# A change to a kernel

A Trainium2 kernel in raw Bass. Each change is traced through the code before it is run; then its result is given, and at the end why.

## The inputs

The reference program's inputs, by name, type and shape:

~~~text
L0_attn_x: float32 [8, 1024, 256]
L0_attn_Wq: float32 [256, 128]
L0_attn_Wk: float32 [256, 128]
L0_attn_Wv: float32 [256, 256]
L0_attn_Wg: float32 [256, 256]
L0_attn_Wgk1: float32 [256, 16]
L0_attn_Wgk2: float32 [16, 128]
L0_attn_bgk2: float32 [128]
L0_attn_Wout: float32 [256, 256]
L0_attn_rms_w: float32 [64]
L0_ffn_ln1_w: float32 [256]
L0_ffn_ln2_w: float32 [256]
L0_ffn_wq: float32 [256, 256]
L0_ffn_wk: float32 [256, 256]
L0_ffn_wv: float32 [256, 256]
L0_ffn_wo: float32 [256, 256]
L0_ffn_gate_w: float32 [8, 256]
L0_ffn_w1: float32 [8, 512, 256]
L0_ffn_w2: float32 [8, 256, 512]
L0_ffn_w3: float32 [8, 512, 256]
~~~

## The kernel

This version passes the check below. Parts that the changes do not touch are left out, as marked.

~~~python
from contextlib import ExitStack
import concourse.bass as bass
from concourse import mybir
def stage_semaphore(nc, stage, name):
    sem = nc.alloc_semaphore(name)
    stage.semaphores.append(sem)
    return sem
class Stage(ExitStack):
    def __init__(self, nc):
        super().__init__()
        self.nc, self.semaphores = nc, []
    def __exit__(self, *error):
# ... lines 13 to 17 left out
def gla_and_projections(nc, ctx, x, Wq, Wk, Wv, Wg, Wgk1, Wgk2, bgk2, Wout, rms_w,
                        ln1_w, wq, wk, wv, x1y_d, qk_d, v_d, n_batches=8):
    P, D, T = 128, 256, 4
    HT = P * T
    C = 32
# ... lines 23 to 26 left out
    ALU, ACT, AX = mybir.AluOpType, mybir.ActivationFunctionType, mybir.AxisListType
    def sb(name, shape, dt=f32):
        return ctx.enter_context(nc.sbuf_tensor("a_" + name, shape, dt))
# ... lines 30 to 36 left out
    ident, ones = sb("ident", [P, P]), sb("ones", [P, P])
# ... lines 38 to 54 left out
    S = sb("S", [P, NC + 1, DV])
# ... lines 56 to 67 left out
    hi, lo = sb("hi", [P, 4, HT], f32r), sb("lo", [P, 4, HT], f32r)
# ... lines 69 to 72 left out
    names = ("w_in", "consts0", "consts", "filled", "wT_ps", "wT_done", "x_in0", "x_in1", "st_done", "mv_done", "rstd_done",
# ... lines 74 to 78 left out
             "qk2_ps", "hi_done", "lo_done", "v2_ps", "v_done", "rstd_eps", "rs_eps", "roots_eps", "stored", "store_free", "zero",
# ... lines 80 to 95 left out
    def _(sp):
# ... lines 97 to 109 left out
        def body(n, half, b, b_next, more, more2):
# ... lines 111 to 114 left out
            for which in (0, 1):
                sp.wait_ge(s["lo_done"], n * 4 + (3, 5)[which])
                for part, buf in ((0, hi), (1, lo)):
# ... lines 118 to 127 left out
    def _(act):
# ... lines 129 to 169 left out
        def body(n, half, b, b_next, more, more2):
# ... lines 171 to 188 left out
            for j in range(4):
                act.wait_ge(s["qk2_ps"], n * 4 + (j + 1))
                A.copy(hi[:, j], p_g[:, j]).then_inc(s["hi_done"], 1)
# ... lines 192 to 200 left out
    def _(dve):
        V_ = nc.vector
# ... lines 203 to 221 left out
        def normalise(f, r):
            dve.wait_ge(s["rstd_done"], f + 1)
            for t in range(T):
                last = V_.tensor_scalar(xn[:, t], xin[:, r, t], mv[:, t, 0:1], rstd[:, t:t + 1], ALU.subtract, ALU.mult)
# ... lines 226 to 230 left out
        def running_sums(f):
# ... lines 232 to 235 left out
            V_.tensor_scalar(zm[:], zm[:], 1.0 / 16.0, -3.0, ALU.mult, ALU.max).then_inc(s["g1"], 1)
            dve.wait_ge(s["g1"], f + 1)
            V_.tensor_tensor_scan(cum[:], keep[:], zm[:], 0.0, ALU.mult, ALU.add).then_inc(s["cum_done"], 1)
# ... lines 239 to 244 left out
        def decayed(f):
# ... lines 246 to 248 left out
            V_.tensor_tensor(kt[:], k_s[:], e_out[:], ALU.mult)
            last = V_.tensor_tensor(qt[:], q_s[:], e_in[:], ALU.mult)
# ... lines 251 to 256 left out
        def states(f, half, chunks):
            dve.wait_ge(s["inc_ps"], f + 1)
            for c in chunks:
# ... lines 260 to 266 left out
                V_.scalar_tensor_tensor(S[:, c + 1], S[:, c], decay[:, c:c + 1], p_f[:, c % 4, (c // 4) * DV:(c // 4 + 1) * DV],
                                        ALU.mult, ALU.add).then_inc(s["S_step"], 1)
# ... lines 269 to 274 left out
        for j in range(3):
            dve.wait_ge(s["wT_ps"], j + 1)
# ... lines 277 to 303 left out
        def body(n, half, b, b_next, more, more2):
# ... lines 305 to 308 left out
            V_.reduce_sum(ss[:], o2[:].rearrange("p t (h v) -> p (t h) v", h=H), AX.X).then_inc(s["ss_done"], 1)
# ... lines 310 to 314 left out
            V_.tensor_tensor(ov, ov, rs[:].rearrange("p (a o) -> p a o", o=1).to_broadcast([P, T * H, DV]), ALU.mult).then_inc(s["on_done"], 1)
            dve.wait_ge(s["on_done"], n1)
            V_.tensor_tensor(o_s[:], o_s[:], G[half][:], ALU.mult).then_inc(s["og_done"], 1)
# ... lines 318 to 335 left out
            for t in range(T):
                last = V_.tensor_scalar(xr[:, t], x1y[:, t, 0], mvb[:, t, 0:1], roots[:, 1, t:t + 1], ALU.subtract, ALU.mult)
# ... lines 338 to 340 left out
            for k in range(2):
                dve.wait_ge(s["xrT_done"], n * 2 + (k + 1))
                V_.scalar_tensor_tensor(xrTl[:, k], p_g[:, 2 + k], ln1w_s[:, k:k + 1], xrT[:, k].bitcast(f32), ALU.mult, ALU.subtract).then_inc(s["xrTl_done"], 1)
# ... lines 344 to 347 left out
            for j in (0, 1):
                dve.wait_ge(s["hi_done"], n * 4 + (j + 1))
                V_.tensor_tensor(lo[:, j], p_g[:, j], hi[:, j].bitcast(f32), ALU.subtract).then_inc(s["lo_done"], 1)
            if more2:
                normalise(n + 2, half)
            for j in (2, 3):
                dve.wait_ge(s["hi_done"], n * 4 + (j + 1))
                V_.tensor_tensor(lo[:, j], p_g[:, j], hi[:, j].bitcast(f32), ALU.subtract).then_inc(s["lo_done"], 1)
            for t in range(T):
                last = V_.tensor_scalar(x1y[:, t, 1], x1y[:, t, 0], mvb[:, t, 0:1], roots[:, 0, t:t + 1], ALU.subtract, ALU.mult)
# ... lines 358 to 362 left out
    def _(pool):
        g = nc.gpsimd
        g.memset(ident[:], 0.0)
# ... lines 366 to 368 left out
        g.affine_select(out=ident[:], in_=ident[:], compare_op=ALU.not_equal, fill=1.0, base=0, pattern=[[-1, P]], channel_multiplier=1)
        m4 = mask[:].rearrange("p (t c j) -> p t c j", c=4, j=C)
        g.affine_select(out=m4, in_=m4, compare_op=ALU.is_ge, fill=0.0, base=0, pattern=[[0, T], [-C, 4], [0, C]], channel_multiplier=1).then_inc(s["zero"], 1)
        pool.wait_ge(s["zero"], 2)
        g.affine_select(out=m4, in_=m4, compare_op=ALU.is_ge, fill=0.0, base=0, pattern=[[0, T], [C, 4], [1, C]], channel_multiplier=-1).then_inc(s["consts0"], 1)
# ... lines 374 to 383 left out
        def hats(f):
# ... lines 385 to 387 left out
            g.tensor_tensor(kh[:], k_s[:], e_tail[:], ALU.mult).then_inc(s["hats"], 1)
            pool.wait_ge(s["exps"], f + 1)
            g.tensor_tensor(qh[:], q_s[:], e_cum[:], ALU.mult).then_inc(s["hats"], 1)
# ... lines 391 to 393 left out
        def body(n, half, b, b_next, more, more2):
# ... lines 395 to 400 left out
            g.tensor_scalar(roots[:, 1], mvb[:, :, 1], 1.0 + EPS, EPS * EPS, ALU.mult, ALU.add).then_inc(s["roots_eps"], 1)
# ... lines 402 to 407 left out
    def _(pe):
        mm, tr = nc.tensor.matmul, nc.tensor.transpose
        pe.wait_ge(s["w_in"], 14 * 16)
        pe.wait_ge(s["consts"], 1)
        for j in range(3):
            for k in range(2):
                for m in range(2):
                    last = tr(p_g[:, j, k * D + m * P:k * D + (m + 1) * P], w_raw[:, j, m, k * P:(k + 1) * P], ident[:])
            last.then_inc(s["wT_ps"], 1)
        pe.wait_ge(s["wT_done"], 3)
        for k in range(2):
            last = tr(p_g[0:16, 3, k * P:(k + 1) * P], Wgk1_s[:, k, :], ident[:])
        last.then_inc(s["gk_ps"], 1)
        pe.wait_ge(s["gk1T_done"], 1)
        for k in range(2):
            last = mm(p_g[:, 3, k * P:(k + 1) * P], Wgk1T[:, k * P:(k + 1) * P], Wgk2_s[:], start=True, stop=True)
        last.then_inc(s["gk_ps"], 1)
        pe.wait_ge(s["front_done"], 1)
        def product(out, wide, x, w, low_ready=None):
            terms = [(0, 0, 0), (0, 0, 1), (0, 1, 0), (0, 1, 1), (1, 0, 0), (1, 0, 1)]
            for i, (px, pw, k) in enumerate(terms):
# ... lines 429 to 431 left out
                last = mm(out, a, b, start=(i == 0), stop=(i == 5))
            return last
        def transposes(dst, src, done, each=False):
            for k in range(2):
                for t in range(T):
                    last = tr(dst[:, k, t * P:(t + 1) * P], src[:, t, k * P:(k + 1) * P], ident[:])
# ... lines 438 to 452 left out
        def key_transposes(f):
            pe.wait_ge(s["vg_taken"], f * T + 1)
            pe.wait_ge(s["hats"], f * 2 + 1)
            for t in range(T):
                last = tr(p_f[:, 3, t * P:(t + 1) * P], kh[:, t * P:(t + 1) * P], ident[:])
            last.then_inc(s["khT_ps"], 1)
        def chunks(f):
# ... lines 460 to 462 left out
            for t in range(T):
                at = slice(t * P, (t + 1) * P)
                for h in range(H):
                    rows = slice(h * DK, (h + 1) * DK)
                    last = mm(p_f[:, h, at], kt[rows, at], qt[rows, at], start=True, stop=True)
                    if t == T - 1:
                        last.then_inc(s["AT_ps"], 1)
            for c in range(4):
                pe.wait_ge(s["AT_done"], f * T + (c + 1))
                pe.sem_inc(s["pe_turn"], 1)
                for t in range(T):
                    for h in range(H):
                        rows = slice(c * C, (c + 1) * C)
                        last = mm(p_f[h * DK:(h + 1) * DK, c, t * DV:(t + 1) * DV], khat[rows, t, h * DK:(h + 1) * DK],
# ... lines 477 to 482 left out
        def body(n, half, b, b_next, more, more2):
# ... lines 484 to 489 left out
            for t in range(T):
                bank, at = t // 2, (t % 2) * D
                for c in range(4):
                    mm(p_g[c * C:(c + 1) * C, bank, at:at + D], qh[:, t * P + c * C:t * P + (c + 1) * C], Sbd[:, t * 4 + c, :],
                       start=True, stop=False, skip_group_check=True)
                for h in range(H):
                    last = mm(p_g[:, bank, at + h * DV:at + (h + 1) * DV], AT[:, h, t * P:(t + 1) * P], V[:, t, h * DV:(h + 1) * DV],
                              start=False, stop=True, skip_group_check=True)
# ... lines 498 to 504 left out
            for t in range(T):
                bank, at = t // 2, (t % 2) * D
                for k in range(2):
                    last = mm(p_g[:, bank, at:at + D], ogT[:, k, t * P:(t + 1) * P], Wout_s[:, k, :], start=(k == 0), stop=(k == 1))
# ... lines 509 to 527 left out
def softmax_attention(nc, ctx, qk_d, v_d, o_d, rd_d, x1y_d, wo, gate_w, ln2_w, ahead, n_batches=8):
    P, N, KT = 128, 1024, 8
    R = 64
    RING = 4
# ... lines 532 to 537 left out
    ALU, ACT, AX = mybir.AluOpType, mybir.ActivationFunctionType, mybir.AxisListType
    SCALE = 0.25
    def sb(name, shape, dt=f32):
        return ctx.enter_context(nc.sbuf_tensor("b_" + name, shape, dt))
    def sem(name):
        return stage_semaphore(nc, ctx, "b_" + name)
    qst = [sb(f"qst{r}", [P, N], f32r) for r in range(RING)]
    kst = [sb(f"kst{r}", [P, N], f32r) for r in range(RING)]
    vst = [sb(f"vst{r}", [P, KT, 2, 32]) for r in range(RING)]
    ones, zrow = sb("ones", [2, N]), sb("zrow", [2, N])
    ident = sb("ident", [P, P])
# ... lines 549 to 560 left out
    names = ("q_zero", "k_zero", "ident0", "id", *(f"rows{r}" for r in range(RING)), "m_ps", "m_red", "hi_done", "hl_done", "mT_ps",
             "e_ps", "e_done", "pv_done", "oT_done", "o_stored", "o_free", "o_last", "ahead_w", "ahead_o", "ahead_id0", "ahead_id", "ahead_n", "ahead_k", "ahead_f", "den_in", "den_rec", "den_hi", "den_done", "den_out",
             *(f"q_in{r}" for r in range(RING)), *(f"m_in{r}" for r in range(RING)), "start")
# ... lines 564 to 577 left out
    def pairs(eng, body):
        for pair in range(PAIRS):
            body(pair, pair // RING, pair % RING, pair < PAIRS - 1, pair < PAIRS - 2, pair < PAIRS - 3)
    block = ctx.enter_context(nc.Block())
    @block.sync
    def _(sp):
# ... lines 584 to 599 left out
        for r in range(RING):
# ... lines 601 to 622 left out
        def body(pair, i, r, more1, more, more3):
            if more3:
                sp.wait_ge(s["pv_done"], pair * KT + 2)
                load(pair + 3, (r + 3) % RING)
            if more1:
                maxima((r + 1) % 2, (r + 1) % RING, pair * SLOTS + (NEG_AT + 4))
# ... lines 629 to 672 left out
    def _(pool):
        g = nc.gpsimd
        for r in range(RING):
            g.memset(qst[r][:].bitcast(f32), 0.0).then_inc(s["q_zero"], 1)
        g.memset(ident[:], 0.0).then_inc(s["ident0"], 1)
        pool.wait_ge(s["ident0"], 1)
        g.affine_select(out=ident[:], in_=ident[:], compare_op=ALU.not_equal, fill=1.0, base=0, pattern=[[-1, P]], channel_multiplier=1).then_inc(s["id"], 1)
        g.memset(ahead.ident[:], 0.0).then_inc(s["ahead_id0"], 1)
        g.iota(head_i[:], [[1, 16], [0, 16]], base=0, channel_multiplier=-1).then_inc(s["ahead_n"], 1)
        pool.wait_ge(s["ahead_id0"], 1)
        g.affine_select(out=ahead.ident[:], in_=ahead.ident[:], compare_op=ALU.not_equal, fill=1.0, base=0, pattern=[[-1, P]], channel_multiplier=1).then_inc(s["ahead_id"], 1)
        pool.wait_ge(s["ahead_id"], 1)
        def split(pair, half):
# ... lines 686 to 688 left out
            g.tensor_copy(hl[:, :, 0], mxq[half][:]).then_inc(s["hi_done"], 1)
            pool.wait_ge(s["hi_done"], pair + 1)
# ... lines 691 to 704 left out
    def _(dve):
        V_ = nc.vector
        V_.memset(ones[:], 1.0)
        V_.memset(zrow[:], 0.0)
        for r in range(RING):
            V_.memset(kst[r][:].bitcast(f32), 0.0).then_inc(s["k_zero"], 1)
        V_.memset(vst[RING - 1][:], 1.0)
# ... lines 712 to 724 left out
        def reduce(pair, half, j):
# ... lines 726 to 729 left out
            V_.reduce_max(mxq[half][:, h, qt:qt + 1], p_m[j % 2][:], AX.X).then_inc(s["m_red"], 1)
# ... lines 731 to 741 left out
    def _(pe):
        mm, tr = nc.tensor.matmul, nc.tensor.transpose
        pe.wait_ge(s["id"], 1)
        pe.wait_ge(s["start"], 1)
        def max_half(pair, r, half):
# ... lines 747 to 750 left out
            mm(p_m[j % 2][:, kh * 512:(kh + 1) * 512], qst[r][rows(h), qt * P:(qt + 1) * P], kst[r][rows(h), kh * 512:(kh + 1) * 512], start=True, stop=True).then_inc(s["m_ps"], 1)
        def max_transpose(pair, bank):
            pe.wait_ge(s["hl_done"], pair + 2)
            tr(p_e[bank][0:32, 0:P], hl[:].rearrange("p h k c -> p (h k c)").bitcast(f32), ident[:]).then_inc(s["mT_ps"], 1)
        def loaded(r, i):
            pe.wait_ge(s[f"q_in{r}"], i * (16 * LOADS) + 16 * LOADS)
        def values(step, part):
# ... lines 758 to 763 left out
            for h in range(2):
                for a in range(2):
                    last = mm(p_o[32 * (2 * h + a):32 * (2 * h + a) + 32, at:at + 256], vst[step // KT % RING][:, step % KT, h, :],
                              probs[(2 * step + h) % BUFS][:, a * 512 + at:a * 512 + at + 256], start=(step % KT == 0 and part == 0), stop=(step % KT == KT - 1), skip_group_check=True)
            if part == 1:
                last.then_inc(s["pv_done"], 1)
        def max_next(half):
            pair, r = half // 32, half // 32 % RING
            if half % 32 == 0:
                loaded(r, pair // RING)
                if pair < RING:
# ... lines 775 to 780 left out
        for part in range(2):
            for g in range(4):
                mm(p_o[32 * g:32 * g + 32, part * 256:part * 256 + 256], vst[RING - 1][:, 0, 0, :], probs[BUFS - 2][:, 0:256], start=(part == 0), stop=False, skip_group_check=True)
        def body(pair, i, r, more1, more, more3):
            pe.wait_ge(s[f"m_in{r}"], i * 32 + 32)
            def scores(e):
                kt, h, a, u = e // 4, e % 4 // 2, e % 2, slot(e) if more1 else e
                pe.wait_ge(s["e_done"], pair * SLOTS + (u + 1))
                mm(p_e[u % EB][:], kst[r][rows(h), kt * P:(kt + 1) * P], qst[r][rows(h), a * 512:(a + 1) * 512], start=True, stop=True).then_inc(s["e_ps"], 1)
# ... lines 790 to 815 left out
class ProjectionTiles:
    def __init__(self, nc, ctx, ident):
        P, D, HT = 128, 256, 512
        f32, f32r = mybir.dt.float32, mybir.dt.float32r
        def sb(name, shape, dt=f32):
            return ctx.enter_context(nc.sbuf_tensor("c_" + name, shape, dt))
        self.wo_raw, self.gw_raw, self.ln2 = sb("wo_raw", [P, 2, D]), sb("gw_raw", [8, D]), sb("ln2", [P, 2])
        self.ident, self.heads = ident, sb("heads", [32, 2, P], f32r)
# ... lines 824 to 831 left out
def output_projection_and_gate(nc, ctx, ahead, o_d, rd_d, x1y_d, out_d, xg_d, ones_r, lower_r, slots, counts, w1, w3, w2, raw, n_batches=8):
    P, D, T, NE = 128, 256, 4, 8
    HT = P * T
    EPS = 1e-5
    f32, f32r = mybir.dt.float32, mybir.dt.float32r
    ALU, ACT, AX = mybir.AluOpType, mybir.ActivationFunctionType, mybir.AxisListType
    def sb(name, shape, dt=f32):
        return ctx.enter_context(nc.sbuf_tensor("c_" + name, shape, dt))
    wo_raw, gw_raw, ln2, ident, heads, oin, rd, xy = ahead.wo_raw, ahead.gw_raw, ahead.ln2, ahead.ident, ahead.heads, ahead.oin, ahead.rd, ahead.xy
# ... lines 841 to 849 left out
    NT = 2 * n_batches * T
    REGION = NT * P
    C = 2 * T
    i32 = mybir.dt.int32
    whole, lower = sb("whole", [P, P]), sb("lower", [P, P])
    expert_i, expert = sb("expert_i", [P, NE], i32), sb("expert", [P, NE])
    within = sb("within", [P, NE, C + 1])
    chosen = sb("chosen", [P, T, 2])
    hot, cum = [sb(f"hot{r}", [P, NE, C + 1], f32r) for r in range(2)], [sb(f"cum{r}", [P, NE, C + 1], f32r) for r in range(2)]
# ... lines 859 to 863 left out
    names = ("lower_done", "iota_done", "start_done", "raw_in", "chosen_done", "hot_done", "cum_done", "slot_ps", "where_done", "slot_done", "wT_ps", "wT_done", "in0", "in1", "sums_in", "sums_rec", "sums_hi", "sums_done", "sums_out", "rd_ps",  "oin0", "oin1", "rd0", "rd1", "in_free", "oT_done", "h_ps", "h_done", "ms_done", "ms_eps",
# ... lines 865 to 875 left out
    def _(sp):
# ... lines 877 to 895 left out
        for j, src in enumerate((w1[0].rearrange("(a p) d -> p a d", p=P), w3[0].rearrange("(a p) d -> p a d", p=P), w2[0].rearrange("(a p) i -> p a i", p=P))):
            sp.dma_start(raw[j][:].rearrange("p (a d) -> p a d", a=src.shape[1]), src).then_inc(s["raw_in"], 16)
        sp.wait_ge(s["raw_in"], 48)
    @block.gpsimd
    def _(pool):
# ... lines 901 to 904 left out
        g.iota(expert_i[:], [[1, NE]], base=0, channel_multiplier=0).then_inc(s["iota_done"], 1)
# ... lines 906 to 957 left out
    def _(dve):
        V_ = nc.vector
        for n, c in (("in_free", 2), ("ms_done", 1)):
            dve.sem_inc(s[n], c)
        def normalised(n, half, b, before):
# ... lines 963 to 967 left out
            V_.tensor_tensor(oT[half][:], oin[half][:], p1[:], ALU.mult).then_inc(s["oT_done"], 1)
        V_.memset(whole[:], 1.0)
        normalised(0, 0, 0, False)
        dve.wait_ge(s["wT_ps"], 1)
# ... lines 972 to 995 left out
        def count(n):
# ... lines 997 to 1002 left out
            V_.tensor_tensor(hot[r][:, :, 1:], chosen[:].rearrange("p t (k o) -> p o (t k)", o=1).to_broadcast([P, NE, C]),
                             expert[:].rearrange("p (e o) -> p e o", o=1).to_broadcast([P, NE, C]), ALU.is_equal).then_inc(s["hot_done"], 1)
            dve.wait_ge(s["hot_done"], 2 * n + 2)
            V_.tensor_tensor_scan(cum[r][:].rearrange("p e c -> p (e c)"), within[:].rearrange("p e c -> p (e c)"), hot[r][:].bitcast(f32).rearrange("p e c -> p (e c)"), 0.0, ALU.mult, ALU.add).then_inc(s["cum_done"], 1)
            dve.wait_ge(s["cum_done"], n + 1)
            if n + 1 < N:
                V_.tensor_copy(hot[1 - r][:, :, 0], cum[r][:, :, C].bitcast(f32)).then_inc(s["hot_done"], 1)
            else:
                V_.tensor_copy(counts[:], cum[r][:, :, C].bitcast(f32)).then_inc(s["hot_done"], 1)
        def place(n):
            r = n % 2
            dve.wait_ge(s["slot_ps"], n + 1)
            V_.tensor_tensor(where[:], p5[:], hot[r][:, :, 1:].bitcast(f32), ALU.mult).then_inc(s["where_done"], 1)
            dve.wait_ge(s["where_done"], n + 1)
            V_.reduce_sum(slots[:, n * C:(n + 1) * C], where[:].rearrange("p e c -> p c e"), AX.X).then_inc(s["slot_done"], 1)
        def shares(n):
# ... lines 1019 to 1023 left out
            V_.tensor_tensor(xg[n % 3][:, :, D + 1], ed[:], xg[n % 3][:, :, D], ALU.mult).then_inc(s["share_done"], 1)
        dve.wait_ge(s["lower_done"], 1)
        V_.tensor_copy(ones_r[:], whole[:])
# ... lines 1027 to 1029 left out
        V_.tensor_scalar(hot[0][:, :, 0], expert[:], float(REGION // P), None, ALU.mult).then_inc(s["start_done"], 1)
        dve.sem_inc(s["hot_done"], 1)
        def body(n, half, b, b_next, before, after):
# ... lines 1033 to 1058 left out
            for t in range(T):
                i = V_.tensor_scalar(xg[n % 3][:, t, 0:D], h[:, t], r_s[:, t:t + 1], None, ALU.mult)
            i.then_inc(s["xg_done"], 1)
        halves(dve, body)
        place(N - 2)
        choose(N - 1)
        count(N - 1)
        place(N - 1)
        shares(N - 1)
    @block.tensor
    def _(pe):
        mm, tr = nc.tensor.matmul, nc.tensor.transpose
        def spread(n, half, b):
            if b > 0:
                pe.wait_ge(s[f"rd{half}"], b * 32)
            if n > 0:
                pe.wait_ge(s["oT_done"], n)
            for k in range(2):
                i = mm(p1[:, k, :], heads[:, k], rd[half][:], start=True, stop=True)
            i.then_inc(s["rd_ps"], 1)
        spread(0, 0, 0)
        for k in range(2):
            for m in range(2):
                tr(p2[:, 0, k * D + m * P:k * D + (m + 1) * P], wo_raw[:, m, k * P:(k + 1) * P], ident[:])
            i = tr(p2[:, 1, k * NE:(k + 1) * NE], gw_raw[:, k * P:(k + 1) * P], ident[0:NE, 0:NE])
        i.then_inc(s["wT_ps"], 1)
        spread(1, 1, 0)
        pe.wait_ge(s["wT_done"], 1)
        def router_transposes(n, half):
            pe.wait_ge(s["xg_done"], n + 1)
            for t in range(T):
                for k in range(2):
                    i = tr(p3[:, k, t * P:(t + 1) * P], xg[n % 3][:, t, k * P:(k + 1) * P], ident[:])
            i.then_inc(s["xgT_ps"], 1)
        def router(n):
            pe.wait_ge(s["xgT_done"], n + 1)
            for t in range(T):
                for k in range(2):
                    i = mm(p4[:, t, :], xgT[:, k, t * P:(t + 1) * P], gwT[:, k, :], start=(k == 0), stop=(k == 1))
            i.then_inc(s["lg_ps"], 1)
        def places(n):
            r = n % 2
            pe.wait_ge(s["cum_done"], n + 1)
            if n > 0:
                pe.wait_ge(s["where_done"], n)
            mm(p5[:], ones_r[:], cum[r][:, :, 0:C], start=True, stop=False)
            mm(p5[:], lower_r[:], hot[r][:, :, 1:], start=False, stop=True).then_inc(s["slot_ps"], 1)
        def body(n, half, b, b_next, before, after):
            n1 = n + 1
            pe.wait_ge(s["oT_done"], n1)
            for t in range(T):
                if before and t % 2 == 0:
                    pe.wait_ge(s["h_done"], 2 * n - 1 + t // 2)
                for k in range(2):
                    i = mm(p2[:, t // 2, (t % 2) * D:(t % 2 + 1) * D], oT[half][:, k, t * P:(t + 1) * P], woT[:, k, :], start=(k == 0), stop=(k == 1))
            i.then_inc(s["h_ps"], 1)
            if before:
                router_transposes(n - 1, 1 - half)
            if n + 2 < N:
                spread(n + 2, half, b + 1)
            if before:
                router(n - 1)
            if n > 1:
                places(n - 2)
        halves(pe, body)
        router_transposes(N - 1, 1)
        places(N - 2)
        router(N - 1)
        places(N - 1)
def invert_places_and_transpose_weights(nc, ctx, ident, ones_r, lower_r, slots, counts, raw, token_of, pick, expert_of, w1, w3, w2, up_hi, up_lo, w2T, NT, TILES):
    P, D, I, NE = 128, 256, 512, 8
    C2 = 2 * NT
    REGION = NT * P
    f32, i32 = mybir.dt.float32, mybir.dt.int32
    ALU, AX = mybir.AluOpType, mybir.AxisListType
    def sb(name, shape, dt=f32):
        return ctx.enter_context(nc.sbuf_tensor("r_" + name, shape, dt))
# ... lines 1136 to 1142 stand in the diff
    past, ex = sb("past", [P, TILES], mybir.dt.bfloat16), sb("ex", [P, TILES])
    ones_b = sb("ones_b", [NE, P], mybir.dt.bfloat16)
    is_pad = [sb(f"is_pad{r}", [P, 2, P], mybir.dt.bfloat16) for r in range(2)]
# ... lines 1146 to 1159 stand in the diff
    p_w = [ctx.enter_context(nc.psum_tensor(f"r_p_w{r}", [P, 512], f32)) for r in range(6)]
    names = ("iotas", "other_done", "rank_ps", "past_done", "ex_ps", "pads", "pad_ps", "ones_done", "n_ps", "dve", "hot", "inv_ps", *(f"raw_in{j}" for j in range(3)), *(f"wT_ps{j}" for j in range(6)), *(f"hi_done{j}" for j in range(4)), *(f"rest_ps{j}" for j in range(4)), *(f"free{j}" for j in range(6)), "less_done")
    s = {n: stage_semaphore(nc, ctx, "r_" + n) for n in names}
    block = ctx.enter_context(nc.Block())
    @block.sync
    def _(sp):
        for e in range(1, NE):
            for j, src in enumerate((w1[e].rearrange("(a p) d -> p a d", p=P), w3[e].rearrange("(a p) d -> p a d", p=P), w2[e].rearrange("(a p) i -> p a i", p=P))):
                sp.wait_ge(s[f"wT_ps{2 * j + 1}"], e)
                sp.dma_start(raw[j][:].rearrange("p (a d) -> p a d", a=src.shape[1]), src).then_inc(s[f"raw_in{j}"], 16)
    @block.scalar
    def _(act):
        for e in range(NE):
            for j in range(6):
                act.wait_ge(s[f"wT_ps{j}"], e + 1)
                if j < 4:
                    nc.scalar.copy(up_hi[:, e, j // 2, j % 2], p_w[j][:]).then_inc(s[f"hi_done{j}"], 1)
                else:
                    nc.scalar.copy(w2T[:, e, 2 * j - 8:2 * j - 6].rearrange("p a n -> p (a n)"), p_w[j][:]).then_inc(s[f"free{j}"], 1)
            for j in range(4):
                act.wait_ge(s[f"rest_ps{j}"], e + 1)
                nc.scalar.copy(up_lo[:, e, j // 2, j % 2], p_w[j][:]).then_inc(s[f"free{j}"], 1)
    @block.gpsimd
    def _(pool):
        g = nc.gpsimd
        g.iota(base_i[:], [[REGION, NE]], base=0, channel_multiplier=0)
        g.iota(iota_i[:], [[1, WIDE]], base=0, channel_multiplier=0)
        g.iota(lanes_i[:], [[0, TILES]], base=0, channel_multiplier=1)
        g.iota(early_i[:], [[P, 2]], base=0, channel_multiplier=1)
        g.iota(val_i[:], [[2 * P, NT], [1, 2]], base=1, channel_multiplier=2).then_inc(s["iotas"], 1)
    @block.vector
    def _(dve):
        V_ = nc.vector
        done = [0]
        def then(ins):
            done[0] += 1
            ins.then_inc(s["dve"], 1)
            dve.wait_ge(s["dve"], done[0])
        V_.memset(ones[:], 1.0).then_inc(s["ones_done"], 1)
        V_.memset(ones_b[:], 1.0)
        V_.memset(first_i[:, 0:1], 1)
        V_.memset(expert_of[:, 0:1], 0)
        V_.tensor_scalar(less[:], ident[:], -1.0, None, ALU.mult).then_inc(s["less_done"], 1)
        then(V_.tensor_copy(slot_i[:], slots[:]))
        V_.tensor_scalar(of_i[:], slot_i[:], REGION.bit_length() - 1, None, ALU.arith_shift_right)
        V_.tensor_scalar(lo_i[:], slot_i[:], P - 1, None, ALU.bitwise_and)
        then(V_.tensor_scalar(hi_i[:], slot_i[:], REGION - 1, None, ALU.bitwise_and))
        V_.tensor_copy(of[:], of_i[:])
        V_.tensor_copy(lo[:], lo_i[:])
        then(V_.tensor_scalar(hi_i[:], hi_i[:], 7, None, ALU.arith_shift_right))
        dve.wait_ge(s["iotas"], 1)
        V_.tensor_copy(hi[:], hi_i[:])
        V_.tensor_copy(base[:], base_i[:])
        V_.tensor_copy(iota[:], iota_i[:])
        V_.tensor_copy(early[:], early_i[:])
        then(V_.tensor_copy(val[:], val_i[:]))
        dve.wait_ge(s["n_ps"], 1)
        then(V_.tensor_tensor(total[:], p_n, base[:], ALU.subtract))
        then(V_.tensor_scalar(full[:], total[:], float(P - 1), None, ALU.add))
        then(V_.tensor_copy(full_i[:], full[:]))
        then(V_.tensor_scalar(full_i[:], full_i[:], 7, None, ALU.arith_shift_right))
        then(V_.tensor_copy(tiles[:], full_i[:]))
        then(V_.tensor_tensor_scan(end[:], ones[:, 0:NE], tiles[:], 0.0, ALU.mult, ALU.add))
        then(V_.tensor_tensor(begin[:], end[:], tiles[:], ALU.subtract))
        then(V_.tensor_tensor(first[:], of[:].rearrange("p (c o) -> p c o", o=1).to_broadcast([P, C2, NE]), iota[:, 0:NE].rearrange("p (o e) -> p o e", o=1).to_broadcast([P, C2, NE]), ALU.is_equal))
        then(V_.tensor_tensor(first[:], first[:], begin[:].rearrange("p (o e) -> p o e", o=1).to_broadcast([P, C2, NE]), ALU.mult))
        then(V_.reduce_sum(first_sum[:], first[:], AX.X))
        then(V_.tensor_tensor(hi[:], hi[:], first_sum[:], ALU.add))
        then(V_.tensor_tensor(which[:], of[:, 0:4].rearrange("p (c o) -> p c o", o=1).to_broadcast([P, 4, NE]), iota[:, 0:NE].rearrange("p (o e) -> p o e", o=1).to_broadcast([P, 4, NE]), ALU.is_equal))
        two = which[:].rearrange("p (t k) e -> p t k e", k=2)
        then(V_.tensor_tensor(chose[:], two[:, :, 0], two[:, :, 1], ALU.add))
        V_.tensor_scalar(other[:], chose[:], -1.0, 1.0, ALU.mult, ALU.add).then_inc(s["other_done"], 1)
        def column(c):
            r = c % RING
            if c >= RING:
                dve.wait_ge(s["inv_ps"], c - RING + 1)
            V_.tensor_scalar(is_lo[r][:], iota[:, 0:P], lo[:, c:c + 1], None, ALU.is_equal)
            V_.tensor_scalar(is_hi[r][:], iota[:, 0:TILES], hi[:, c:c + 1], val[:, c:c + 1], ALU.is_equal, ALU.mult).then_inc(s["hot"], 1)
        def ranks():
            dve.wait_ge(s["other_done"], 1)
            dve.wait_ge(s["rank_ps"], 1)
            then(V_.scalar_tensor_tensor(rank[:], p_rank, 1.0, other[:].bitcast(f32), ALU.add, ALU.mult))
            then(V_.tensor_scalar(rank[:], rank[:], -1.0, None, ALU.add))
            then(V_.tensor_scalar(lone[:], tiles[:], 0.0, 4.0 * TILES, ALU.is_equal, ALU.mult))
            then(V_.tensor_tensor(lone[:], lone[:], begin[:], ALU.add))
            then(V_.tensor_tensor(own[:], end[:], ident[:, 0:NE], ALU.mult))
            then(V_.reduce_sum(end_of[:], own[:], AX.X))
            V_.tensor_scalar(past[:], iota[:, 0:TILES], end_of[:, 0:1], None, ALU.is_ge).then_inc(s["past_done"], 1)
        def experts_of_tiles():
            dve.wait_ge(s["ex_ps"], 1)
            then(V_.tensor_copy(ex[:], p_ex))
            V_.tensor_scalar(expert_of[:, 1:TILES + 1], ex[0:1, :], float(NE - 1), None, ALU.min)
            V_.tensor_scalar(none_i[:], ex[:], float(NE), None, ALU.is_ge)
            V_.tensor_tensor(first_i[:, 1:TILES], ex[:, 1:TILES], ex[:, 0:TILES - 1], ALU.not_equal)
        def pads(e):
            r = e % 2
            if e > 1:
                dve.wait_ge(s["pad_ps"], e - 1)
            V_.tensor_scalar(is_first[r][:], iota[:, 0:TILES], lone[:, e:e + 1], None, ALU.is_equal)
            for j in range(2):
                last = V_.tensor_scalar(is_pad[r][:, j], iota[:, 0:P], rank[:, j, e:e + 1], early[:, j:j + 1], ALU.is_equal, ALU.mult)
            last.then_inc(s["pads"], 1)
        per = C2 // NE
        for e in range(NE):
            if e == 1:
                ranks()
            if e == 2:
                experts_of_tiles()
            if e > 0:
                pads(e - 1)
            if e == NE - 1:
                pads(e)
            for i in range(per):
                column(e * per + i)
        dve.wait_ge(s["pad_ps"], NE)
        V_.tensor_copy(pad_i[:], p_pad)
        dve.wait_ge(s["inv_ps"], C2)
        V_.tensor_scalar(valid[:], p_inv[:], 0.0, None, ALU.is_gt)
        V_.tensor_scalar(empty_i[:], p_inv[:], 0.0, None, ALU.is_equal)
        then(V_.tensor_scalar(inv_i[:], p_inv[:], -1.0, 0.0, ALU.add, ALU.max))
        V_.tensor_scalar(choice_i[:], inv_i[:], 1, None, ALU.bitwise_and)
        then(V_.tensor_scalar(token_of[:], inv_i[:], 1, None, ALU.arith_shift_right))
        then(V_.tensor_copy(before_i[:, 1:TILES], token_of[:, 0:TILES - 1]))
        then(V_.copy_predicated(before_i[:], first_i[:], pad_i[:]))
        then(V_.copy_predicated(before_i[:], none_i[:], lanes_i[:]))
        V_.copy_predicated(token_of[:], empty_i[:], before_i[:])
        then(V_.tensor_tensor(pick[:, :, 1], choice_i[:], valid[:], ALU.mult))
        then(V_.tensor_tensor(pick[:, :, 0], valid[:], pick[:, :, 1], ALU.subtract))
    @block.tensor
    def _(pe):
        mm, tr = nc.tensor.matmul, nc.tensor.transpose
        pe.wait_ge(s["ones_done"], 1)
        mm(p_n, ones[:], counts[:], start=True, stop=True).then_inc(s["n_ps"], 1)
        def column(c):
            pe.wait_ge(s["hot"], c + 1)
            mm(p_inv[:], is_lo[c % RING][:], is_hi[c % RING][:], start=(c == 0), stop=(c == C2 - 1), skip_group_check=True).then_inc(s["inv_ps"], 1)
        def transposes(e, j):
            if e > 0:
                pe.wait_ge(s[f"raw_in{j}"], e * 16)
            for half in range(2):
                b = 2 * j + half
                if e > 0:
                    pe.wait_ge(s[f"free{b}"], e)
                for i in range(4):
                    if j < 2:
                        src = raw[j][:].rearrange("p (a d) -> p a d", a=4)[:, i, half * P:(half + 1) * P]
                    else:
                        src = raw[j][:].rearrange("p (a i) -> p a i", a=2)[:, i % 2, (2 * half + i // 2) * P:(2 * half + i // 2 + 1) * P]
                    if j < 2:
                        last = mm(p_w[b][:, i * P:(i + 1) * P], src, ident[:], start=(i == 0), stop=False, is_transpose=True, skip_group_check=True)
                    else:
                        last = tr(p_w[b][:, i * P:(i + 1) * P], src, ident[:])
                last.then_inc(s[f"wT_ps{b}"], 1)
        def rest(e, b):
            pe.wait_ge(s[f"hi_done{b}"], e + 1)
            mm(p_w[b][:], less[:], up_hi[:, e, b // 2, b % 2], start=False, stop=True, skip_group_check=True).then_inc(s[f"rest_ps{b}"], 1)
        def pads(e):
            pe.wait_ge(s["pads"], e + 1)
            for j in range(2):
                last = mm(p_pad, is_pad[e % 2][:, j], is_first[e % 2][:], start=(e == 0 and j == 0), stop=(e == NE - 1 and j == 1), skip_group_check=True)
            last.then_inc(s["pad_ps"], 1)
        per = C2 // NE
        pe.wait_ge(s["less_done"], 1)
        for e in range(NE):
            for j in range(3):
                transposes(e, j)
            for b in range(4):
                rest(e, b)
            if e == 0:
                pe.wait_ge(s["other_done"], 1)
                mm(p_rank, lower_r[:], other[:], start=True, stop=False, skip_group_check=True)
                mm(p_rank[:, 1], ones_r[:], other[:, 0], start=False, stop=True, skip_group_check=True).then_inc(s["rank_ps"], 1)
            if e == 1:
                pe.wait_ge(s["past_done"], 1)
                mm(p_ex, ones_b[:], past[0:NE, :], start=True, stop=True).then_inc(s["ex_ps"], 1)
            if e > 0:
                pads(e - 1)
            if e == NE - 1:
                pads(e)
            for i in range(per):
                column(e * per + i)
def experts(nc, ctx, ident, xg_d, up_hi, up_lo, w2T, ln2_w, token_of, pick, expert_of, out_d, TILES):
    P, D, I, NE = 128, 256, 512, 8
    f32, f32r, i32 = mybir.dt.float32, mybir.dt.float32r, mybir.dt.int32
    ALU, ACT = mybir.AluOpType, mybir.ActivationFunctionType
    def sb(name, shape, dt=f32):
        return ctx.enter_context(nc.sbuf_tensor("d_" + name, shape, dt))
    ln2 = sb("ln2", [P, 2])
    tok, to = [sb(f"tok{r}", [P, 1], i32) for r in range(4)], [sb(f"to{r}", [P, 1], i32) for r in range(2)]
    xs = [sb(f"xs{r}", [P, D + 2]) for r in range(4)]
    part, share = [sb(f"part{r}", [P, 2]) for r in range(4)], [sb(f"share{r}", [P, 1]) for r in range(4)]
    xh, xl = [sb(f"xh{r}", [P, 2, P], f32r) for r in range(2)], [sb(f"xl{r}", [P, 2, P], f32r) for r in range(2)]
    act_s, h = [sb(f"act{r}", [P, I]) for r in range(2)], [sb(f"h{r}", [P, I]) for r in range(2)]
    hT = [sb(f"hT{r}", [P, 4, P]) for r in range(2)]
    y = [sb(f"y{r}", [P, D]) for r in range(2)]
    p_x = ctx.enter_context(nc.psum_tensor("d_p_x", [P, 4, P], f32))
    p_up = [ctx.enter_context(nc.psum_tensor(f"d_p_up{r}", [P, 2, I], f32)) for r in range(2)]
    p_h = ctx.enter_context(nc.psum_tensor("d_p_h", [P, 4, P], f32))
    p_y = ctx.enter_context(nc.psum_tensor("d_p_y", [P, 512], f32))
    names = ("tok_done", "turn", "part_done", "share_done", *(f"x_in{r}" for r in range(4)), "xT_ps", "xh_done", "xT_done",
             "ln_in", "up_ps", "act_done", "h_done", "hT_ps", "hT_done", "y_ps", "y_done", "to_done", "y_out0", "y_out1", "y_free", "start")
    s = {n: stage_semaphore(nc, ctx, "d_" + n) for n in names}
    block = ctx.enter_context(nc.Block())
    @block.sync
    def _(sp):
        with nc.allow_non_contiguous_dma("256 weights, once"):
            sp.dma_start(ln2[:], ln2_w.rearrange("(k p) -> p k", p=P)).then_inc(s["ln_in"], 16)
    @block.gpsimd
    def _(pool):
        g = nc.gpsimd
        def gather(m, r):
            g.tensor_copy(tok[r][:], token_of[:, bass.ds(m, 1)]).then_inc(s["tok_done"], 1)
            pool.wait_ge(s["tok_done"], m - 2)
            pool.sem_inc(s["turn"], 1)
            g.indirect_dma_start(xs[r][:], None, xg_d, bass.IndirectOffsetOnAxis(ap=tok[r][:, 0:1], axis=0)).then_inc(s[f"x_in{r}"], 16)
        def scatter(m, q, i, previous):
            r = q % 2
            g.tensor_copy(to[r][:], token_of[:, bass.ds(m, 1)]).then_inc(s["to_done"], 1)
            pool.wait_ge(s["to_done"], m + 1)
            if previous:
                pool.wait_ge(s[f"y_out{1 - r}"], i * 32 + (0, 16, 16, 32)[q])
                pool.sem_inc(s["y_free"], 1)
            pool.wait_ge(s["y_done"], m + 3)
            pool.sem_inc(s["turn"], 1)
            g.indirect_dma_start(out_d, bass.IndirectOffsetOnAxis(ap=to[r][:, 0:1], axis=0), y[r][:], None, compute_op=ALU.add).then_inc(s[f"y_out{r}"], 16)
        for m in range(3):
            g.indirect_dma_start(xs[m][:], None, xg_d, bass.IndirectOffsetOnAxis(ap=token_of[:, m:m + 1], axis=0)).then_inc(s[f"x_in{m}"], 16)
        def round(i, first, last):
            for q in range(4):
                m = i * 4 + q
                if not last or q == 0:
                    if not first or q > 0:
                        pool.wait_ge(s["xT_ps"], m)
                        pool.wait_ge(s["share_done"], m)
                    gather(m + 3, (q + 3) % 4)
                scatter(m, q, i, not first or q > 0)
        round(0, True, False)
        with pool.Fori(1, TILES // 4 - 1) as i:
            round(i, False, False)
        round(TILES // 4 - 1, False, True)
        pool.wait_ge(s["y_out1"], 16 * TILES // 2)
    @block.scalar
    def _(act):
        def transposed(m, r):
            act.wait_ge(s["hT_ps"], m + 1)
            nc.scalar.copy(hT[1 - r][:], p_h[:]).then_inc(s["hT_done"], 1)
        with act.Fori(0, TILES // 2) as i:
            for r in (0, 1):
                m = i * 2 + r
                act.wait_ge(s["up_ps"], 2 * m + 1)
                nc.scalar.activation(act_s[r][:], p_up[r][:, 0], ACT.Silu).then_inc(s["act_done"], 1)
                transposed(m, r)
        transposed(TILES, 0)
    @block.vector
    def _(dve):
        V_ = nc.vector
# ... lines 1416 to 1420 left out
        def scaled(m, r):
            dve.wait_ge(s["xT_ps"], m + 1)
            for k in range(2):
                last = V_.tensor_scalar(xh[r][:, k], p_x[:, k], ln2[:, k:k + 1], None, ALU.mult)
            last.then_inc(s["xh_done"], 1)
            dve.wait_ge(s["xh_done"], m + 1)
            for k in range(2):
                last = V_.scalar_tensor_tensor(xl[r][:, k], p_x[:, k], ln2[:, k:k + 1], xh[r][:, k].bitcast(f32), ALU.mult, ALU.subtract)
            last.then_inc(s["xT_done"], 1)
        def shared(m, q):
            V_.tensor_tensor(part[q][:], xs[q][:, D:D + 2], pick[:, bass.ds(m, 1), :].rearrange("p o k -> p (o k)"), ALU.mult).then_inc(s["part_done"], 1)
            dve.wait_ge(s["part_done"], m + 1)
            V_.tensor_tensor(share[q][:], part[q][:, 0:1], part[q][:, 1:2], ALU.add).then_inc(s["share_done"], 1)
        def evacuate(m, q):
# ... lines 1435 to 1437 left out
            V_.tensor_scalar(y[1 - r][:], p_y[:, 0:D], share[(q + 3) % 4][:, 0:1], None, ALU.mult).then_inc(s["y_done"], 1)
        scaled(0, 0)
        shared(0, 0)
        def tile(m, q, more):
# ... lines 1442 to 1448 left out
            V_.tensor_tensor(h[r][:], act_s[r][:], p_up[r][:, 1], ALU.mult).then_inc(s["h_done"], 1)
            evacuate(m, q)
        with dve.Fori(0, TILES // 4 - 1) as i:
            for q in range(4):
                tile(i * 4 + q, q, True)
        for q in range(4):
            tile(TILES - 4 + q, q, q < 3)
        evacuate(TILES, 0)
    @block.tensor
    def _(pe):
        mm, tr = nc.tensor.matmul, nc.tensor.transpose
# ... lines 1460 to 1462 left out
        def input_transposes(q, count):
            pe.wait_ge(s[f"x_in{q}"], count)
            for k in range(2):
                last = tr(p_x[:, k, :], xs[q][:, k * P:(k + 1) * P], ident[:])
            last.then_inc(s["xT_ps"], 1)
        def up(m, r, u, e):
            parts = [(xh, up_hi, 0), (xh, up_lo, 0), (xl, up_hi, 0), (xh, up_hi, 1), (xh, up_lo, 1), (xl, up_hi, 1)]
            for j, (x, w, k) in enumerate(parts):
                last = mm(p_up[r][:, u], x[r][:, k], w[:, bass.ds(e, 1), u, k, :].rearrange("p o n -> p (o n)"), start=(j == 0), stop=(j == 5))
            last.then_inc(s["up_ps"], 1)
        def inner_transposes(m, r):
            pe.wait_ge(s["h_done"], m + 1)
            for k in range(4):
                last = tr(p_h[:, k, :], h[r][:, k * P:(k + 1) * P], ident[:])
            last.then_inc(s["hT_ps"], 1)
        def down(m, r, e):
            pe.wait_ge(s["hT_done"], m + 1)
            pe.wait_ge(s["y_done"], m + 1)
            for k in range(4):
                last = mm(p_y[:, 0:D], hT[r][:, k], w2T[:, bass.ds(e, 1), k, :].rearrange("p o n -> p (o n)"), start=(k == 0), stop=(k == 3))
# ... lines 1483 to 1496 left out
        with pe.Fori(0, TILES // 4 - 1) as i:
            round(i, False)
        round(TILES // 4 - 1, True)
        inner_transposes(TILES, 1)
        down(TILES, 1, expert(TILES - 1))
def layer_kernel(nc, x, Wq, Wk, Wv, Wg, Wgk1, Wgk2, bgk2, Wout, rms_w, ln1_w, ln2_w, wq, wk, wv, wo, gate_w, w1, w2, w3, out):
    B, N, D = x.shape
    P = 128
    NT = B * N // P
    NE = gate_w.shape[0]
    TILES = 2 * NT + NE
    f32, i32 = mybir.dt.float32, mybir.dt.int32
# ... lines 1509 to 1516 left out
    with ExitStack() as ctx:
        def sb(name, shape, dt=f32):
            return ctx.enter_context(nc.sbuf_tensor(name, shape, dt))
        counts, ident = sb("counts", [P, NE]), sb("ident", [P, P])
        ones_r, lower_r = sb("ones_r", [P, P], mybir.dt.float32r), sb("lower_r", [P, P], mybir.dt.float32r)
        token_of, pick = sb("token_of", [P, TILES], i32), sb("pick", [P, TILES, 2])
        expert_of = sb("expert_of", [1, TILES + 1], i32)
# ... lines 1524 to 1528 left out
        with ExitStack() as tiles:
            ahead = ProjectionTiles(nc, tiles, ident)
            with Stage(nc) as stage:
                softmax_attention(nc, stage, qk_d, v_d, o_d, rd_d, x1y_d, wo, gate_w, ln2_w, ahead, B)
            with Stage(nc) as stage:
                output_projection_and_gate(nc, stage, ahead, o_d, rd_d, x1y_d, out_d, xg_d, ones_r, lower_r, slots, counts, w1, w3, w2, raw, B)
        with ExitStack() as weights:
# ... lines 1536 to 1538 left out
            with Stage(nc) as stage:
                invert_places_and_transpose_weights(nc, stage, ident, ones_r, lower_r, slots, counts, raw, token_of, pick, expert_of, w1, w3, w2, up_hi, up_lo, w2T, NT, TILES)
            with Stage(nc) as stage:
                experts(nc, stage, ident, xg_d, up_hi, up_lo, w2T, ln2_w, token_of, pick, expert_of, out_d, TILES)
# ... lines 1543 to 1564 left out
~~~

## The check

Each version is built for the chip and then run in the instruction-level simulator with its race detector on. The run must end, and the outputs must be finite and agree with the reference within bounds. A version can fail by a data race, a semaphore race, a deadlock, NaN or inf, wrong values, a read of memory that it has not written, or a refusal by the build. The simulator fills memory that was never written with NaN and refuses most reads of bytes that still belong to an earlier tile.

## Change 1, to the kernel above

~~~diff
--- before.py
+++ after.py
@@ -1136,7 +1136,11 @@
     ones = sb("ones", [P, P])
     less = sb("less", [P, P], mybir.dt.float32r)
     WIDE = max(P, TILES)
-    iota_i, iota = sb("iota_i", [P, WIDE], i32), sb("iota", [P, WIDE])
+    RING = 16
+    lo_tiles, hi_tiles = sb("lo_tiles", [P, RING, P]), sb("hi_tiles", [P, RING, WIDE])
+    is_lo, is_hi = [lo_tiles[:, r] for r in range(RING)], [hi_tiles[:, r, 0:TILES] for r in range(RING)]
+    spare = [hi_tiles[:, r].bitcast(i32) for r in range(8, 14)]
+    iota_i, iota = spare[0], sb("iota", [P, WIDE])
     lanes_i, early_i, early = sb("lanes_i", [P, TILES], i32), sb("early_i", [P, 2], i32), sb("early", [P, 2])
     which, chose, other, rank = sb("which", [P, 4, NE]), sb("chose", [P, 2, NE]), sb("other", [P, 2, NE], mybir.dt.float32r), sb("rank", [P, 2, NE])
     lone, own, end_of = sb("lone", [P, NE]), sb("own", [P, NE]), sb("end_of", [P, 1])
@@ -1146,14 +1150,12 @@
     is_first = [sb(f"is_first{r}", [P, TILES], mybir.dt.bfloat16) for r in range(2)]
     first_i, none_i, pad_i = sb("first_i", [P, TILES], i32), sb("none_i", [P, TILES], i32), sb("pad_i", [P, TILES], i32)
     valid, empty_i, inv_i, choice_i, before_i = sb("valid", [P, TILES]), sb("empty_i", [P, TILES], i32), sb("inv_i", [P, TILES], i32), sb("choice_i", [P, TILES], i32), sb("before_i", [P, TILES], i32)
-    val_i, val = sb("val_i", [P, C2], i32), sb("val", [P, C2])
+    val_i, val = spare[1][:, 0:C2], sb("val", [P, C2])
     base_i, base = sb("base_i", [P, NE], i32), sb("base", [P, NE])
     total, full, full_i, tiles, end, begin = sb("total", [P, NE]), sb("full", [P, NE]), sb("full_i", [P, NE], i32), sb("tiles", [P, NE]), sb("end", [P, NE]), sb("begin", [P, NE])
-    slot_i, of_i, of, hi_i, lo_i, hi, lo = sb("slot_i", [P, C2], i32), sb("of_i", [P, C2], i32), sb("of", [P, C2]), sb("hi_i", [P, C2], i32), sb("lo_i", [P, C2], i32), sb("hi", [P, C2]), sb("lo", [P, C2])
-    first, first_sum = sb("first", [P, C2, NE]), sb("first_sum", [P, C2])
-    RING = 4
-    is_lo = [sb(f"is_lo{r}", [P, P]) for r in range(RING)]
-    is_hi = [sb(f"is_hi{r}", [P, TILES]) for r in range(RING)]
+    slot_i, of_i, hi_i, lo_i = (spare[r][:, 0:C2] for r in range(2, 6))
+    of, hi, lo = sb("of", [P, C2]), sb("hi", [P, C2]), sb("lo", [P, C2])
+    first, first_sum = lo_tiles[:, 8:16].rearrange("p r (c e) -> p (r c) e", e=NE), sb("first_sum", [P, C2])
     p_s = ctx.enter_context(nc.psum_tensor("r_p_s", [P, 512], f32))
     p_n, p_rank, p_ex, p_pad = p_s[:, 0:NE], p_s[:, 16:32].rearrange("p (j e) -> p j e", j=2), p_s[:, 32:32 + TILES], p_s[:, 256:256 + TILES]
     p_inv = ctx.enter_context(nc.psum_tensor("r_p_inv", [P, TILES], f32))
~~~

### Trace

1. The diff, hunk by hunk, all in `invert_places_and_transpose_weights`.
- Hunk 1: `RING` becomes 16. `lo_tiles` is [P,16,P] fp32 and `hi_tiles` is [P,16,WIDE] fp32. `is_lo[r]` and `is_hi[r]` become views of slot r. `spare[0..5]` are int32 views of `hi_tiles` slots 8 to 13. `iota_i` is slot 8.
- Hunk 2: `val_i` is slot 9, `slot_i` slot 10, `of_i` slot 11, `hi_i` slot 12, `lo_i` slot 13, each cut to `0:C2`. `first` is slots 8 to 15 of `lo_tiles`, rearranged. The old `RING = 4` and the separate ring tensors go. No instruction, semaphore or PSUM tensor changes in text; the wait `inv_ps >= c - RING + 1` changes in value.

2. Numbers. With B = 8 and N = 1024: NT = 64, C2 = 128, TILES = 136, WIDE = 136, `per` = 16. A `hi_tiles` slot is 136 × 4 = 544 bytes per partition, a `lo_tiles` slot 512 bytes.

3. Shapes. `iota_i` is [P,136] int32 and the iota pattern `[[1, WIDE]]` gives 136 elements. `val_i` takes `[[2 * P, NT], [1, 2]]`, 128 elements, inside 136. Does `first` keep its shape? `lo_tiles[:, 8:16]` is [P,8,128]; with e = 8, c = 16, so `(r c)` is 128 = C2. The slot step is 128 = 16 × 8, so r and c merge into one uniform dimension. The result is [P,128,8], as before.

4. Legality. All views lie in SBUF, start at multiples of 4 bytes, and keep the partition in dim 0 with later steps inside the row. GpSimd writes only SBUF. The matmul operands `is_lo[r][:]` [128,128] and `is_hi[r][:]` [128,136] stay fp32, contiguous per partition; the output `p_inv` is still 136 columns of one bank.

5. Space. New: `lo_tiles` 8192 + `hi_tiles` 8704 = 16896 bytes per partition. Removed: `iota_i` 544, `val_i` 512, four int32 tensors 2048, `first` 4096, `is_lo` 2048, `is_hi` 2176, together 11424. Growth is 5472 bytes. `up_hi`, `up_lo`, `w2T` and `raw` are allocated in lines left out, so the total cannot be formed. From the printed indices, and assuming 4-byte elements, `up_hi` and `up_lo` are 8 × 2 × 2 × 512 × 4 = 64 KiB each, `w2T` 8 × 4 × 256 × 4 = 32 KiB, `raw` 3 × 4 KiB: 172 KiB. The other tensors of this stage and the outer ones come to roughly 15 KiB, so with 16.5 KiB of ring the estimate is near 204 KiB. The Trainium skill, "SBUF — State Buffer", puts the usable size at about 208 KiB. The margin is thin, and bytes cannot be added up without the unseen lines. The `experts` stage, under the same weights, holds about 24 KiB of its own and passes; this stage now holds about 28 KiB. The printed lines show no overflow.

6. First writers under the new names. Slot 8: `g.iota(iota_i[:], ...)` writes all 136 columns, and DVE reads it after `dve.wait_ge(s["iotas"], 1)`. Slot 9: `g.iota(val_i[:], ...)` carries that increment itself. Slot 10: `tensor_copy(slot_i[:], slots[:])`. Slots 11, 12, 13: the three `tensor_scalar` on `slot_i`, after a `then`. `first` is written whole by the `is_equal` before it is multiplied and reduced. Columns 128 to 135 of slots 9 to 13 are unwritten at first, but nothing reads them before `column` writes `is_hi[r]` over `0:TILES`. Slots 8 and 9 (GpSimd) and 10 to 13 (DVE) are disjoint bytes, so the early concurrent writes do not meet.

7. Reuse of the spare slots. Does `column(c)` for c = 8..13 overwrite data still to be read? Last accesses: slot 8 by `tensor_copy(iota[:], iota_i[:])`, slot 9 by `then(V_.tensor_copy(val[:], val_i[:]))`, slot 10 by the `hi_i` mask, slot 11 by `tensor_copy(of[:], of_i[:])`, slot 13 by `tensor_copy(lo[:], lo_i[:])`, slot 12 by `tensor_copy(hi[:], hi_i[:])`. All stand before the `val` copy, whose `then` waits on `s["dve"]`, and many more `then` waits follow before the loop. The Trainium skill, "PSUM — Partial Sum Buffer", gives the VectorE queue as strict FIFO and an attached increment as firing on completion. The reads without their own increment rely on the later `then`, and more than twenty DVE instructions lie between them and column 8. The GpSimd writes to slots 8 and 9 precede through `iotas`. `lanes_i`, read at the very end by `copy_predicated`, is not aliased. No printed line touches `iota_i`, `val_i`, `slot_i`, `of_i`, `hi_i` or `lo_i` inside or after the loop.

8. Reuse of `first`. Its last read is `then(V_.reduce_sum(first_sum[:], first[:], AX.X))`, which waits for its own completion. `is_lo[8]` is first written at c = 8, much later. `ranks`, `pads` and `experts_of_tiles` do not use `first`. That wait closes the question.

9. The ring. c = 0..15 write slots 0..15 with no wait; PE reads slot c after `hot >= c + 1`. c = 16: r = 0, waits `inv_ps >= 1`, the completion of matmul 0, the last reader of slot 0. c = 70: r = 6, waits 55, matmul 54, and 54 % 16 = 6. c = 127: r = 15, waits 112, matmul 111, slot 15. Both engines use the same `RING`, and each semaphore has one incrementing engine.

10. Deadlock. DVE e = 0 now issues 16 columns freely. e = 1: `ranks` waits `rank_ps`, which PE gives in e = 0 after `other_done`; column 16 waits PE column 0. e = 2: `ex_ps` needs `past_done`, given in `ranks`. `pads(2)` waits `pad_ps >= 1`, which PE gives in e = 1. Every ring wait is weaker than before, so no cycle appears.

11. PSUM. DVE can now run 16 columns ahead of PE, not 4. Does it read bank `p_s` while PE writes it? DVE reads `p_rank` at e = 1 after `rank_ps`; the next PE write there, `p_ex`, waits `past_done`, issued after that read and five further `then` waits. DVE reads `p_ex` at e = 2 after `ex_ps >= 1`. PE follows the `p_ex` matmul directly with `pads(0)`, writing `p_pad` in the same bank; its wait `pads >= 1` was met in DVE's e = 1.

12. That overlap needs the old and new order compared. With RING = 4, DVE's column 31 waited `inv_ps >= 28`, PE column 27, which follows PE `pads(0)` in e = 1. Matmuls complete in program order (the Trainium skill, "TensorE: Matmul & The Clock Gate"), so `pads(0)` had finished before `tensor_copy(ex[:], p_ex)`. With RING = 16, column 31 waits `inv_ps >= 16`, PE column 15, in e = 0. The read of `p_ex` is then ordered only after `ex_ps`. The two `p_pad` matmuls write columns 256..391 of `p_s`, 128 partitions, while DVE reads columns 32..167 of the same 2 KiB bank. No semaphore orders them; `pad_ps` is first awaited at `pads(2)`, in e = 3. Both start right after the `p_ex` matmul.

13. Remaining: PE `pads(1)` waits `pads >= 2`, after the `ex` copy's `then`. The final reads wait `pad_ps >= NE` and `inv_ps >= C2`.

14. Weighing. The aliases are closed by the `then` waits. A refusal for space would come first but rests on unseen lines. The printed lines show an unordered TensorE write and VectorE read on one PSUM bank, at disjoint columns, which collide on the chip, on every schedule unordered. The forecast is a data race at `tensor_copy(ex[:], p_ex)` against PE `pads(0)`.

Verdict before the run: it fails with a data race (chance of passing: 12 in 100).

### Result

The version failed with a data race.

~~~text
PsumBankConflict: PSUM bank conflict (core 0): DVE READ(r_p_s) and the earlier PE WRITE(r_p_s) both use PSUM bank 0, partitions 0-31, and nothing orders them: the earlier instruction is PE instruction #12628 and engine DVE is only synchronized with PE instructions through #12626.
Prior Instruction I-26981 :  PE Matmult out=[dt.float32@r_p_s_set+256:[[512, 128], [1, 136]]] in=[dt.bfloat16@r_is_first0_set:[[136, 128], [1, 136]], dt.bfloat16@r_is_pad0_set+128:[[256, 128], [1, 128]]] start_tensor_calc=False stop_tensor_calc=False tile_size=(128, 128) tile_position=(0, 0)  update:S[r_pad_ps]++1
Current Instruction I-26523 : DVE TensorCopy wait:S[r_ex_ps]>=1 out=[dt.float32@r_ex_set:[[136, 128], [1, 136]]] in=[dt.float32@r_p_s_set+32:[[512, 128], [1, 136]]]  update:S[r_dve]++1
~~~

## Trying a fix

Step 12 found it: the prior matmul, reading `is_pad0` at +128 and raising `r_pad_ps`, is `pads(0)` with j = 1, PE #12628; the `ex` copy's wait on `r_ex_ps` leaves DVE synchronized only through #12626. The copy must also wait for the first `pad_ps` count.

~~~diff
--- before.py
+++ after.py
@@ -1250,4 +1250,5 @@
         def experts_of_tiles():
             dve.wait_ge(s["ex_ps"], 1)
+            dve.wait_ge(s["pad_ps"], 1)
             then(V_.tensor_copy(ex[:], p_ex))
             V_.tensor_scalar(expert_of[:, 1:TILES + 1], ex[0:1, :], float(NE - 1), None, ALU.min)
~~~

PE gives the first `pad_ps` count after both `pads(0)` matmuls, and `pads(1)` waits for `pads >= 2`, which DVE raises only after the `ex` copy, so that read stands between the two. No cycle forms: `pads(0)` needs only `pads >= 1`, raised in e = 1. The second `pad_ps` increment is ordered after the new wait. The other bank reads and the aliases looked closed; a fault that the first one hid is the remaining risk. Chance of passing: 92 in 100.

The patched version passed the check.

The pass confirms that the wait on `pad_ps` orders `tensor_copy(ex[:], p_ex)` after `pads(0)`, and the check found no second fault behind it; the patched version was not run on a chip. It cures the fault and gives up the overlap of that copy with `pads(0)`. The `ex_ps` wait is now implied. "must also wait" is too strong: holding PE's `pads(0)` until the copy is complete would order the pair too.

## Why change 1 failed

The rule is in the Trainium skill, "PSUM — Partial Sum Buffer": TensorE writes and VectorE reads are to be kept apart by bank and quadrant, not by address. Before the change only ring waits gave that order, those of columns 20 to 31, of which step 12 names the last, as a side effect of `RING = 4`.

On a chip, the pair would be harmed whenever the two overlap, by a collision error and wrong reads; not run.

The trace in hindsight. The forecast was right. Step 12 decided it, comparing the wait of column 31 under both rings and naming the pair that the message reports. One figure in step 5 is false: "The `experts` stage ... holds about 24 KiB"; its printed tensors add up to 22640 bytes, about 22 KiB. Step 5 rested on left-out allocations and on assumed 4-byte elements; the version built and ran, so space was no fault. Step 2 took B = 8 and N = 1024 from other functions; the 136 in the message confirms TILES. The patched version keeps the aliases of steps 6 to 8 as they were, and it passed.

To carry over. When a ring between two engines is deepened, recompute its reuse wait at each trip and list the other accesses that the old, tighter wait also ordered. Look first at tensors packed into one PSUM bank that two engines access.
